# A change to a kernel

A Trainium2 kernel in raw Bass. Each change is traced through the code before it is run; then its result is given, and at the end why.

## The inputs

The reference program's inputs, by name, type and shape:

~~~text
x: float32 [4, 256, 256]
ctx_2048: float32 [4, 256, 256]
mask_BxS2_bk0: bool [4, 256]
L0_attn_Wq: float32 [256, 2048]
L0_attn_bq: float32 [2048]
L0_attn_Wk: float32 [256, 512]
L0_attn_bk: float32 [512]
L0_attn_Wv: float32 [256, 512]
L0_attn_bv: float32 [512]
L0_attn_Wo: float32 [2048, 256]
L0_attn_bo: float32 [256]
L0_ffn_c_fc: float32 [256, 1024]
L0_ffn_c_proj: float32 [256, 1024]
L1_attn_w_q: float32 [256, 256]
L1_attn_w_k: float32 [256, 256]
L1_attn_w_v: float32 [256, 256]
L1_attn_w_o: float32 [256, 256]
L1_xattn_wq: float32 [256, 256]
L1_xattn_bq: float32 [256]
L1_xattn_wkv: float32 [512, 256]
L1_xattn_bkv: float32 [512]
L1_xattn_wp: float32 [256, 256]
L1_xattn_bp: float32 [256]
L1_ffn_w1: float32 [1024, 256]
L1_ffn_b1: float32 [1024]
L1_ffn_w2: float32 [256, 1024]
L1_ffn_b2: float32 [256]
L2_attn_Wq: float32 [256, 256]
L2_attn_Wk: float32 [64, 256]
L2_attn_Wv: float32 [64, 256]
L2_attn_Wo: float32 [256, 256]
L2_ffn_router_w: float32 [8, 256]
L2_ffn_w1: float32 [8, 256, 64]
L2_ffn_w2: float32 [8, 64, 256]
L2_ffn_w3: float32 [8, 256, 64]
L3_attn_W_in: float32 [256, 1024]
L3_attn_conv_w: float32 [512, 1, 3]
L3_attn_conv_b: float32 [512]
L3_attn_W_x: float32 [512, 160]
L3_attn_W_dt: float32 [128, 512]
L3_attn_b_dt: float32 [512]
L3_attn_A_log: float32 [512, 16]
L3_attn_D: float32 [512]
L3_attn_W_out: float32 [512, 256]
L3_xattn_ln_w: float32 [256]
L3_xattn_ln_b: float32 [256]
L3_xattn_wq: float32 [2048, 256]
L3_xattn_wq_scale: float32 []
L3_xattn_q_in_scale: float32 [256]
L3_xattn_wqx: float32 [2048, 256]
L3_xattn_wqx_scale: float32 []
L3_xattn_qx_in_scale: float32 [256]
L3_xattn_wk: float32 [1024, 256]
L3_xattn_wk_scale: float32 []
L3_xattn_k_in_scale: float32 [256]
L3_xattn_wv: float32 [1024, 256]
L3_xattn_wv_scale: float32 []
L3_xattn_v_in_scale: float32 [256]
L3_xattn_w_kv_x: float32 [2048, 256]
L3_xattn_qln_w: float32 [128]
L3_xattn_qln_b: float32 [128]
L3_xattn_kln_w: float32 [128]
L3_xattn_kln_b: float32 [128]
L3_xattn_qxln_w: float32 [128]
L3_xattn_qxln_b: float32 [128]
L3_xattn_kxln_w: float32 [128]
L3_xattn_kxln_b: float32 [128]
L3_xattn_wproj: float32 [256, 4096]
L3_xattn_proj_w_scale: float32 []
L3_xattn_proj_in_scale: float32 []
L3_xattn_proj_smooth: float32 [4096]
L3_ffn_norm_w: float32 [256]
L3_ffn_router_w: float32 [32, 256]
L3_ffn_w1: float32 [32, 256, 256]
L3_ffn_w2: float32 [32, 128, 256]
L3_ffn_sg: float32 [256, 256]
L3_ffn_su: float32 [256, 256]
L3_ffn_sd: float32 [256, 256]
~~~

## The kernel

This version passes the check below. Parts that the changes do not touch are left out, as marked.

~~~python
from contextlib import ExitStack
import numpy as np
import concourse.bass as bass
from concourse import mybir
F32 = mybir.dt.float32
BF16 = mybir.dt.bfloat16
I32 = mybir.dt.int32
I16 = mybir.dt.int16
U8 = mybir.dt.uint8
ALU = mybir.AluOpType
ACT = mybir.ActivationFunctionType
AX = mybir.AxisListType
B, S, D, NT = 4, 256, 256, 8
# ... lines 14 to 21 stand in the diff
        self.sems, self.own, self.handle = sems, own, handle
        self.count = dict.fromkeys(self.ENGINES, 0)
        self.reached = {e: {} for e in self.ENGINES}
        self.transfers = 0
        self.flip = 0
    def wait(self, eng, waits):
        for w in waits:
            if w is None:
                continue
            if isinstance(w, list):
                self.wait(eng, w)
# ... lines 33 to 36 left out
    def put(self, eng, fn, *waits, inc=True):
        self.wait(eng, waits)
        if inc:
            self.count[eng] += 1
        if eng == self.own:
            ins = fn(self.handle)
            if inc:
                ins.then_inc(self.sems[eng], 1)
        return (eng, self.count[eng])
    def pe(self, fn, *waits, inc=True):
        return self.put("pe", fn, *waits, inc=inc)
    def dve(self, fn, *waits):
        return self.put("dve", fn, *waits)
    def act(self, fn, *waits):
        return self.put("act", fn, *waits)
    def pool(self, fn, *waits):
        return self.put("pool", fn, *waits)
    def dma(self, dst, src, *waits):
        return self.dmas([(dst, src)], *waits)
    def dmas(self, pairs, *waits):
# ... lines 57 to 59 left out
        if self.own == "sp":
            for dst, src in pairs:
                self.handle.dma_start(dst, src).then_inc(self.sems[name], 16)
# ... lines 63 to 65 left out
    def gate(self, tokens):
        for e in self.ENGINES:
            self.wait(e, tokens)
    def mm(self, out, pairs, *waits, start=True, stop=True, check=True):
        n = len(pairs)
        for i, (l, r) in enumerate(pairs):
            t = self.pe(lambda e, l=l, r=r, i=i: e.matmul(out, l, r, start=start and i == 0,
                                                          stop=stop and i == n - 1,
                                                          skip_group_check=not check),
                        *(waits if i == 0 else ()), inc=i == n - 1)
        return t
    def tr(self, out, in_, ident, *waits, inc=True):
        return self.pe(lambda e: e.transpose(out, in_, ident), *waits, inc=inc)
    def copy(self, out, in_, *waits, eng=None):
        if eng is None:
            self.flip ^= 1
            eng = "act" if self.flip else "dve"
        if eng == "act":
# ... lines 84 to 104 stand in the diff
        out[name] = (at, n)
        at += n
    return out, at
PARAMS = [("ident", 128), ("mask", 128), ("bq0", 16), ("bk0", 4), ("bv0", 512), ("bo0", 256),
# ... lines 109 to 115 stand in the diff
           ("wq1x", 512), ("wk1x", 1024), ("wv1x", 512), ("wp1x", 512),
# ... lines 117 to 123 stand in the diff
    def __init__(self, mem, dram, out, q, first, last):
        self.dram, self.out, self.q = dram, out, q
        self.X, self.C, self.Cb, self.Z, self.W, self.K = mem[0:6]
        self.banks = Ring(mem[6:14])
        self.ident = self.C[:, 0:128]
        self.identb = self.Cb[:, 0:128]
        self.maskb = self.Cb[:, 128:256]
        self.mhalf = self.Z[:, 0:1]
        self.loads()
        stages = [self.l0_attn, self.l0_xattn, self.l0_ffn, self.l1_attn, self.l1_xattn, self.l1_ffn,
                  self.l2_attn, self.l2_xattn, self.l2_ffn, self.l3_attn, self.l3_xattn, self.l3_ffn]
        for n in range(last):
            if n >= first:
                self.mark = q.all_so_far()
                q.gate(self.mark)
                stages[n]()
            self.after_stage(n)
        done = [q.dma(self.out[t * 128:(t + 1) * 128, :], self.x(t), self.xt[t]) for t in range(NT)]
        q.gate(done)
    def x(self, t):
        return self.X[:, t * 256:(t + 1) * 256]
    def p(self, name, rows=128):
        at, n = PL[name]
        return self.C[0:rows, at:at + n]
    def w(self, name):
# ... lines 149 to 162 stand in the diff
            a = a.rearrange("p (a b) -> p a b", b=shape[1])
        if len(shape) == 3:
            a = a.rearrange("p (a b c) -> p a b c", b=shape[1], c=shape[2])
        return a
    def load_w(self, name, at, *waits):
        n = dict(WEIGHTS)[name]
        self.wat[name] = (at, n)
        self.wt[name] = self.q.dma(self.W[:, at:at + n], self.dram[name], *waits)
        return at + n
    def loads(self):
        q = self.q
        self.wat, self.wt = {}, {}
        xv = self.dram["x"].rearrange("(t p) d -> t p d", p=128)
        self.xt = [q.dma(self.x(t), xv[t]) for t in range(NT)]
        self.t_par = q.dma(self.C[:, :], self.dram["params"])
        at = 0
        for name in ("Wq0", "Wk0", "Wv0", "Wo0", "cfc", "cproj", "wq1", "wk1", "wv1", "wo1",
                     "wq1x", "wk1x", "wv1x", "wp1x", "w11", "w21"):
            at = self.load_w(name, at)
        t0 = q.dve(lambda e: e.memset(self.Z[:, 0:1], -0.5))
        t1 = q.dve(lambda e: e.tensor_copy(self.identb, self.ident), self.t_par)
        t2 = q.dve(lambda e: e.tensor_copy(self.maskb, self.C[:, 128:256]), self.t_par)
        self.consts = [t0, t1, t2, self.t_par]
        q.gate(self.consts)
    def after_stage(self, n):
        done = self.q.all_so_far() + list(self.wt.values())
        if n == 2:
            at = 0
# ... lines 191 to 197 stand in the diff
            at = 0
            for name in ("wproj", "wkx3"):
                at = self.load_w(name, at, done)
    def moments(self, src, n, eps, st, mv, rstd, *waits):
        q = self.q
        c = (n + 511) // 512
        for i in range(c):
            t = q.dve(lambda e, i=i: e.bn_stats(st[:, i * 6:i * 6 + 6], src[:, i * 512:min(n, i * 512 + 512)]), *waits)
        t = q.dve(lambda e: e.bn_aggr(mv, st[:, 0:6 * c]), t)
# ... lines 207 to 225 stand in the diff
        b = self.banks.take()
        ps = b.ap[:, :] if dt == F32 else b.ap[:, :].bitcast(dt)
        idn = self.ident if dt == F32 else self.identb
        for k in range(n):
            t = q.tr(ps[:, k * 128:(k + 1) * 128], src[:, k * 128:(k + 1) * 128], idn,
                     *(waits if k == 0 else ()), b.free if k == 0 else None, inc=k == n - 1)
        self.t_flip = t
        t = q.copy(dst, ps[:, 0:n * 128].rearrange("p (k n) -> p k n", k=n), t, *free, eng=eng)
        b.release(t)
        return t
    def exps(self, item, causal, sums):
# ... lines 237 to 239 left out
        P, st = self.ring_p.take(), self.ring_s.take()
        item["P"], item["st"] = P, st
        if causal:
            cuts = [(0, 128), (128, 384)]
            t = q.mm(b.ap[:, 0:128], [(qa[:, 0:128], ka[:, 0:128]), (self.identb, self.maskb)], b.free, *item["waits"])
            q.mm(b.ap[:, 128:256], [(qa[:, 128:256], ka[:, 0:128])])
            t = q.mm(b.ap[:, 256:384], [(qa[:, 128:256], ka[:, 128:256]), (self.identb, self.maskb)])
        else:
            cuts = [(0, 256), (256, 512)]
            q.mm(b.ap[:, 0:256], [(qa[:, 0:128], ka)], b.free, *item["waits"])
# ... lines 250 to 252 left out
        if causal:
            for a, (c0, c1) in enumerate(cuts):
                tm = q.dve(lambda e, a=a, c0=c0, c1=c1: e.tensor_reduce(nm[:, a:a + 1], b.ap[:, c0:c1], AX.X, ALU.max,
                                                                        negate=True), t, st.free)
        else:
            tm = q.dve(lambda e: e.tensor_reduce(nm, b.ap[:, :].rearrange("p (a k) -> p a k", a=2), AX.X, ALU.max,
# ... lines 259 to 273 left out
    def flip_p(self, item, causal):
        q = self.q
        P, b, T = item["P"], self.banks.take(), self.ring_t.take()
        item["T"] = T
        cols = [(0, 0), (128, 128), (256, 256)] if causal else [(0, 0), (256, 128), (128, 256), (384, 384)]
        for i, (c0, c1) in enumerate(cols):
            t = q.tr(b.ap[:, c1:c1 + 128], P.ap[:, c0:c0 + 128], self.ident, item["t"], b.free if i == 0 else None,
# ... lines 281 to 302 stand in the diff
            t = self.q.mm(b.ap[:, 0:256], [(v(item, k), T.ap[:, k * 256:(k + 1) * 256]) for k in range(2)],
                          item["tT"], b.free, *item["vwaits"])
            T.release(t)
            b.release(done(item, b.ap[:, 0:256], t))
        return finish
    def small_values(self, causal, dv, per, v, done):
        O = {}
        def finish(item):
            h, T = item["h"], item["T"]
            if h == 0:
                O["b"] = [self.banks.take(), self.banks.take()]
            for a in range(2):
                o = O["b"][a]
                if causal:
                    blocks = [(0, 0)] if a == 0 else [(128, 0), (256, 1)]
                else:
                    blocks = [(a * 128, 0), (256 + a * 128, 1)]
                t = self.q.mm(o.ap[:, h * (dv + 1):(h + 1) * (dv + 1)],
                              [(T.ap[:, c:c + 128], v(item, k)) for c, k in blocks],
                              item["tT"], o.free if h == 0 else None, *item["vwaits"])
            T.release(t)
            if h == per - 1:
                for a in range(2):
                    O["b"][a].release(done(item["b"], a, O["b"][a].ap[:, 0:per * (dv + 1)].rearrange(
                        "p (h d) -> p h d", h=per), t))
        return finish
    def o_rows(self, dst, r, O, heads, dv, t, *waits):
# ... lines 330 to 333 left out
    def project(self, dst, pairs, fn, *waits):
        b = self.banks.take()
        ps = b.ap[:, 0:dst]
        t = self.q.mm(ps, pairs, b.free, *waits)
        t = fn(ps, t)
        b.release(t)
        return t
    def add_x(self, t, ps, tok, *waits):
        q = self.q
        self.xt[t] = q.dve(lambda e: e.tensor_tensor(self.x(t), ps, self.x(t), ALU.add), tok, self.xt[t], *waits)
        return self.xt[t]
    def axpy_x(self, t, ps, scalar, tok, *waits):
        q = self.q
        self.xt[t] = q.dve(lambda e: e.scalar_tensor_tensor(self.x(t), ps, scalar, self.x(t), ALU.mult, ALU.add),
                           tok, self.xt[t], *waits)
        return self.xt[t]
    def bias_x(self, t, row, *waits):
        q = self.q
        self.xt[t] = q.pool(lambda e: e.tensor_tensor(self.x(t), self.x(t), row, ALU.add), self.xt[t], *waits)
    def round_fp8(self, out, v, tmp, sum_, *waits, add="dve"):
        q = self.q
        wide = v.dtype == F32
        it, bits = (I32, 0x7F800000) if wide else (I16, 0x7F80)
        t = q.dve(lambda e: e.tensor_scalar(tmp.bitcast(it), v.bitcast(it), bits, None, ALU.bitwise_and), *waits)
# ... lines 358 to 396 left out
        t1 = q.dve(lambda e: e.memset(L[0:1, 32:160], 1.0))
# ... lines 398 to 404 left out
        xn, xnT = self.norm_x()
# ... lines 406 to 461 left out
        xn, xnT = self.norm_x(transposed=False)
# ... lines 463 to 479 left out
        rs = Ring([self.new(256) for _ in range(2)])
# ... lines 481 to 518 left out
        xn, xnT = self.norm_x()
        c1, c2 = self.new(2, 1024), self.new(8, 256, dt=BF16)
        c1b, tmp = self.new(2048, dt=BF16), self.new(2048)
        sm = self.new(8)
        t1 = self.ternary(c1b, self.w("cfc"), 262144.0, 1e-5, sm[:, 0:1], sm[:, 1:2], sm[:, 2:3], tmp, self.wt["cfc"],
                          summed=self.Z[:, 1:2])
        tc1 = q.pool(lambda e: e.tensor_copy(c1.rearrange("p a b -> p (a b)"), c1b), t1)
        t2 = self.ternary(c2.rearrange("p a b -> p (a b)"), self.w("cproj"), 262144.0, 1e-5, sm[:, 3:4], sm[:, 4:5],
                          sm[:, 5:6], tmp, self.wt["cproj"], t1)
# ... lines 528 to 556 left out
        def out(t, o, tok, oT, *waits):
            tt = self.flip_tile(oT.ap, o, 2, tok, free=[oT.free])
            tf = self.t_flip
            self.project(256, [(oT.ap[:, k, :], Wo[:, k, :]) for k in range(2)],
                         lambda ps, tk: self.add_x(t, ps, tk), tt, *waits)
            oT.release(self.xt[t])
            return tf
# ... lines 564 to 567 left out
        xn, xnT = self.norm_x()
# ... lines 569 to 572 left out
        t1 = [q.pool(lambda e, v=v: e.memset(v[:, :, :, 16:17], 1.0)) for v in rv]
# ... lines 574 to 576 left out
        items = []
        ends = {}
# ... lines 579 to 619 left out
        xn, xnT = self.norm_x(transposed=False)
# ... lines 621 to 626 left out
        tz = q.pool(lambda e: e.memset(wqT[:, :, :, 16:32], 0.0))
# ... lines 628 to 657 left out
        t1 = [q.pool(lambda e, v=v: e.memset(v[:, :, :, 16:17], 1.0)) for v in rv]
# ... lines 659 to 661 left out
        ends = {}
# ... lines 663 to 707 left out
        tm = self.moments(src, n, 1e-5, st[:, 0:12], st[:, 12:14], st[:, 14:15], *waits)
# ... lines 709 to 711 left out
        t2 = q.dve(lambda e: e.reciprocal(sc[:, 1:2], sc[:, 0:1]), tr)
        t2 = q.dve(lambda e: e.tensor_scalar(sc[:, 1:2], sc[:, 1:2], 127.0, None, ALU.mult), t2)
# ... lines 714 to 718 left out
        xn, xnT = self.norm_x(transposed=False)
        w1, w2 = self.new(2, 1024, dt=BF16), self.new(8, 256, dt=BF16)
        tmp, sm = self.new(2048), self.new(8)
        t1 = self.ternary(w1.rearrange("p a b -> p (a b)"), self.w("w11"), 262144.0, 1e-8, sm[:, 0:1], sm[:, 1:2],
                          sm[:, 2:3], tmp, self.wt["w11"])
        t2 = self.ternary(w2.rearrange("p a b -> p (a b)"), self.w("w21"), 262144.0, 1e-8, sm[:, 3:4], sm[:, 4:5],
                          sm[:, 5:6], tmp, self.wt["w21"], t1)
        st, sc = self.new(NT, 2, 16), self.new(NT, 2, 4)
# ... lines 727 to 766 left out
        xn, xnT = self.norm_x()
# ... lines 768 to 772 left out
        t1 = [q.pool(lambda e, v=v: e.memset(v[:, :, :, 8:9], 1.0)) for v in rv]
# ... lines 774 to 776 left out
        ends = {}
# ... lines 778 to 817 left out
    def l2_xattn(self):
# ... lines 819 to 822 left out
        cv = ctx.rearrange("p (t d) -> p t d", t=8)
# ... lines 824 to 826 left out
        xn, xnT = self.norm_x()
        m, mm, va = self.new(4, 256), self.new(4, 256), self.new(4)
        tm = q.dve(lambda e: e.tensor_copy(m.rearrange("p a b -> p (a b)"), mk8), tk8)
        tm2 = q.dve(lambda e: e.tensor_scalar(mm, m, 1.0, 1.0e30, ALU.subtract, ALU.mult), tm)
        tva = q.dve(lambda e: e.tensor_reduce(va, m, AX.X, ALU.max), tm)
        rs = Ring([self.new(256) for _ in range(2)])
        rP = Ring([self.new(256) for _ in range(2)])
        rT = Ring([self.new(2, 128) for _ in range(2)])
        st = self.new(NT, 4)
        for t in range(NT):
# ... lines 837 to 843 left out
            ts = q.dve(lambda e, Sm=Sm, b=b: e.tensor_tensor(Sm.ap, Sm.ap, mm[:, b, :], ALU.add), ts, tm2)
# ... lines 845 to 849 left out
            tr = q.dve(lambda e, t=t, b=b: e.tensor_tensor(st[:, t, 3:4], st[:, t, 2:3], va[:, b:b + 1], ALU.mult), tr, tva)
# ... lines 851 to 859 left out
        ext, rep, m8, sel = s.ap[:, 0:n], s.ap[:, 48:48 + n], s.ap[:, 96:104], s.ap[:, 104:112]
        ex, sm = s.ap[:, 112:112 + E], s.ap[:, 152:154]
        t0 = q.dve(lambda e: e.tensor_copy(ext[:, 0:E], ps), tok, s.free)
        tr = t0
        t = q.dve(lambda e: e.max(m8, ext[:, 0:E]), t0)
        t1 = q.dve(lambda e: e.tensor_copy(sel[:, 0:k], m8[:, 0:k]), t)
# ... lines 866 to 876 left out
        aps = [self.new(160) for _ in range(2)]
# ... lines 878 to 884 left out
    def l2_ffn(self):
        q = self.q
        self.area()
        xn, xnT = self.norm_x()
# ... lines 889 to 896 left out
        ring = self.top_ring(8, 2)
        gate = self.new(NT, 8)
# ... lines 899 to 906 left out
        tb = [q.pool(lambda e, k=k: e.tensor_copy(xb[:, k, :], xnT[:, k, :]), self.t_xnT) for k in range(2)]
# ... lines 908 to 911 left out
        th = {}
        for c in range(2):
            cs = slice(c * 512, (c + 1) * 512)
            for i in range(4):
                b1, b3 = self.banks.take(), self.banks.take()
                v, g, u = r1.take(), re.take(), r3.take()
                t1 = q.mm(b1.ap[:, :], [(w1[:, k, i * 128:(i + 1) * 128], xb[:, k, cs]) for k in range(2)], tb, wb["te1"], b1.free)
                t3 = q.mm(b3.ap[:, :], [(w3[:, k, i * 128:(i + 1) * 128], xb[:, k, cs]) for k in range(2)], wb["te3"], b3.free)
                t1 = q.act(lambda e: e.activation(v.ap, b1.ap[:, :], ACT.Copy), t1, v.free)
# ... lines 921 to 934 left out
            for t in range(4 * c, 4 * c + 4):
                for pair in ((0, 2), (1, 3), (4, 6), (5, 7)):
# ... lines 937 to 941 left out
                    tk = q.act(lambda e: e.activation(o.ap, b.ap[:, :], ACT.Copy), tk, o.free)
                    b.release(tk)
                    for n, x in enumerate(pair):
                        self.axpy_x(t, o.ap[:, n * 256:(n + 1) * 256], gate[:, t, x:x + 1], tk, tg[t])
# ... lines 946 to 1054 stand in the diff
        sc6 = self.p("scal")
        hw = self.p("hw")
        small = self.new(64)
# ... lines 1058 to 1069 left out
        r8 = [Ring([self.new(512, dt=BF16) for _ in range(2)]) for _ in range(2)]
        r16 = Ring([self.new(512, dt=BF16) for _ in range(2)])
        rs32 = Ring([self.new(512) for _ in range(2)])
# ... lines 1073 to 1079 stand in the diff
        def prep(b):
            bt = batches[b] = dict(xs=rxs.take(), ctx=rctx.take(), txs=[], users=[])
            bt["tc"] = q.dma(bt["ctx"].ap, cdram[:, :, b * 256:(b + 1) * 256], self.mark, bt["ctx"].free)
            ln = rln.take()
            tl = []
            def tile(a):
                t = 2 * b + a
                X, Y = rx.take(), rx2.take()
# ... lines 1088 to 1123 left out
        def unit_a(u):
# ... lines 1125 to 1131 left out
            U = units[u] = dict(bank=bk)
# ... lines 1133 to 1160 left out
        def unit_b1(u):
# ... lines 1162 to 1165 left out
            U = units[u]
# ... lines 1167 to 1179 left out
        def unit_b2(u):
            if u % 4 == 3:
                return
            U = units[u]
# ... lines 1184 to 1191 left out
        def unit_c(u):
# ... lines 1193 to 1208 left out
            else:
                dst, free = g["Q"].ap[:, :, (j - 1) * 128:j * 128], g["Q"].free
                wc, bc = hws[:, 2 * cross:2 * cross + 1], hws[:, 2 * cross + 1:2 * cross + 2]
# ... lines 1212 to 1216 left out
        def finish(it):
            s, g = it["s"], groups[it["s"] // 4]
            cross, h = s // 16 % 2, s % 16
            i, b, T = s % 4, self.banks.take(), it["T"]
            t = q.mm(b.ap[:, 0:256], [(g["V"].ap[:, k, (i // 2) * 128:(i // 2 + 1) * 128], T.ap[:, k * 256:(k + 1) * 256])
                                      for k in range(2)], it["tT"], b.free, *g["tv"])
            T.release(t)
            if i == 3:
                g["V"].release(t)
            if s % 2 == 0:
                pairs[s // 2] = dict(y=r8[0].take(), t=[])
            P = pairs[s // 2]
            y = P["y"]
            col = rsm[:, 16 * cross + h:16 * cross + h + 1]
            t = q.act(lambda e: e.activation(y.ap[:, (s % 2) * 256:(s % 2 + 1) * 256], b.ap[:, 0:256], ACT.Copy, scale=col),
                      t, y.free, t_s)
            b.release(t)
            P["t"].append(t)
        def quant_pair(n):
            P = pairs[n]
# ... lines 1237 to 1241 left out
        def out_pair(n):
            P = pairs.pop(n)
# ... lines 1244 to 1247 left out
            for i in range(2):
                for a in range(2):
                    t = q.mm(bo.ap[:, a * 256:(a + 1) * 256],
                             [(P["o"].ap[:, i * 256 + a * 128:i * 256 + (a + 1) * 128], wproj[:, 2 * w + i, :])],
                             P["t"], self.wt["wproj"], bo.free if w == 0 else None,
                             start=w == 0 and i == 0 and a == 0, stop=w == 15 and i == 1, check=False)
            P["o"].release(t)
            if w == 15:
# ... lines 1256 to 1262 stand in the diff
        items = {}
        for s in range(-LEAD, N + 6):
            if s >= 0 and s % 32 == 6 and s // 32 < 3:
                todo = prep(s // 32 + 1)
# ... lines 1267 to 1270 left out
            if 0 <= s < N:
                g, i = groups[s // 4], s % 4
                items[s] = dict(s=s, q=g["Q"].ap[:, i, :], k=g["K"].ap[:, i // 2, :], waits=g["tq"])
# ... lines 1274 to 1290 left out
    def l3_ffn(self):
# ... lines 1292 to 1294 left out
        at = 22800
        for name in ("sg", "su", "sd"):
            at = self.load_w(name, at, done)
        slots = Ring([self.W[:, i * 768:(i + 1) * 768] for i in range(28)])
# ... lines 1299 to 1307 left out
        xn, xnT = self.norm_x(transposed=False)
        fT = self.new(2, 1024)
        st = self.new(NT, 4)
        rx = Ring([self.new(256) for _ in range(2)])
        ring = self.top_ring(32, 4)
        gate = self.new(NT, 32)
        rw = self.p("rw3").rearrange("p (k e) -> p k e", k=2)
        tf, tg = [], []
        for t in range(NT):
            X = rx.take()
# ... lines 1318 to 1339 left out
        rs = Ring([self.new(512) for _ in range(2)])
# ... lines 1341 to 1356 left out
        last = None
        for e in range(32):
            s, te = experts[e]
            w1 = s.ap[:, 0:512].rearrange("p (k n) -> p k n", k=2)
            for c in range(2):
# ... lines 1362 to 1365 left out
                last = (lambda e=e, c=c, a=a, ta=ta, s=s: experts_out(e, c, a, ta, s.ap[:, 512:768]))
# ... lines 1367 to 1371 left out
        for c in range(2):
            cs = slice(c * 512, c * 512 + 512)
            parts = [swiglu(lambda k, i=i: sg[:, k, i * 128:(i + 1) * 128], lambda k, i=i: su[:, k, i * 128:(i + 1) * 128],
                            cs, self.wt["sg"], self.wt["su"]) for i in range(2)]
            for t in range(4 * c, 4 * c + 4):
                self.project(256, [(parts[i][0].ap[:, (t % 4) * 128:(t % 4 + 1) * 128], sd[:, i, :]) for i in range(2)],
                             lambda ps, tok, t=t: self.add_x(t, ps, tok), parts[0][1], parts[1][1], self.wt["sd"])
# ... lines 1379 to 1385 left out
def cols(v):
# ... lines 1387 to 1391 left out
def layout(i):
    a = {k: np.asarray(v) for k, v in i.items()}
    f = np.float32
    par = {
# ... lines 1396 to 1405 left out
        "ins": np.concatenate([cols(a[f"L3_xattn_{n}_in_scale"]) for n in ("q", "qx", "k", "v")], 1),
        "smooth": cols(a["L3_xattn_proj_smooth"]),
        "hw": np.concatenate([a[f"L3_xattn_{n}_{c}"].reshape(128, 1) for n in ("qln", "kln", "qxln", "kxln")
                              for c in "wb"], 1),
# ... lines 1410 to 1415 stand in the diff
    w = {
        "Wq0": a["L0_attn_Wq"], "Wk0": a["L0_attn_Wk"], "Wv0": a["L0_attn_Wv"], "Wo0": a["L0_attn_Wo"],
        "cfc": a["L0_ffn_c_fc"], "cproj": a["L0_ffn_c_proj"].T,
        "wq1": padded(a["L1_attn_w_q"], 16, 16), "wk1": padded(a["L1_attn_w_k"], 16, 16), "wv1": a["L1_attn_w_v"],
        "wo1": a["L1_attn_w_o"],
        "wq1x": a["L1_xattn_wq"], "wk1x": padded(a["L1_xattn_wkv"][:256].T, 16, 16), "wv1x": a["L1_xattn_wkv"][256:].T,
        "wp1x": a["L1_xattn_wp"],
        "w11": a["L1_ffn_w1"].T, "w21": a["L1_ffn_w2"].T,
        "wq2": q2.reshape(256, 1024), "wk2": padded(a["L2_attn_Wk"].T, 8, 8), "wv2": a["L2_attn_Wv"].T,
# ... lines 1425 to 1431 stand in the diff
        "m2": a["L3_ffn_w2"].transpose(1, 0, 2).reshape(128, -1),
        "sg": a["L3_ffn_sg"], "su": a["L3_ffn_su"], "sd": a["L3_ffn_sd"],
    }
# ... lines 1435 to 1443 left out
def program(nc, dram, out, first=0, last=12):
    with ExitStack() as ctx:
        mem = [ctx.enter_context(nc.sbuf_tensor(n, [128, c], dt)) for n, c, dt in
               (("X", 2048, F32), ("C", PCOLS, F32), ("Cb", 256, BF16), ("Z", 8, F32), ("W", WCOLS, F32), ("K", WKCOLS, F32))]
        mem += [ctx.enter_context(nc.psum_tensor(f"ps{i}", [128, 512], F32)) for i in range(8)]
# ... lines 1449 to 1454 left out
        def _(e):
            Net(mem, dram, out, Queues(sems, "sp", e), first, last)
        @block.tensor
        def _(e):
            Net(mem, dram, out, Queues(sems, "pe", e), first, last)
        @block.vector
        def _(e):
            Net(mem, dram, out, Queues(sems, "dve", e), first, last)
        @block.scalar
        def _(e):
            Net(mem, dram, out, Queues(sems, "act", e), first, last)
        @block.gpsimd
        def _(e):
            Net(mem, dram, out, Queues(sems, "pool", e), first, last)
def kernel(**inputs):
# ... lines 1470 to 1473 left out
    dram = {k[3:]: nc.dram_tensor(k, v.shape, mybir.dt.from_np(v.dtype), kind="ExternalInput").ap()
# ... lines 1475 to 1479 left out
~~~

## The check

Each version is built for the chip and then run in the instruction-level simulator with its race detector on. The run must end, and the outputs must be finite and agree with the reference within bounds. A version can fail by a data race, a semaphore race, a deadlock, NaN or inf, wrong values, a read of memory that it has not written, or a refusal by the build. The simulator fills memory that was never written with NaN and refuses most reads of bytes that still belong to an earlier tile. The race detector takes semaphore waits and drains, with what follows from them, as order. Queue order serves between TensorE's matmuls and transposes, except in the row-tile case below; on another engine it does not order a compute instruction's write after an earlier compute instruction's read, whatever the distance. It also counts as data races, when nothing orders them, two engines on one PSUM bank and 32-partition quadrant, reads included; two matmuls from different row tiles of one tiling mode into one bank and quadrant; and two Pool instructions in which different Q7 cores both read or both write the same 16 partitions, the cores being counted from each operand's start partition. A wait on an engine's compute instruction covers its earlier compute instructions. Most reads of SBUF or PSUM bytes last written under another tensor's name are refused, padding included.

## Change 1, to the kernel above

~~~diff
--- before.py
+++ after.py
@@ -14,8 +14,8 @@
 RND = 12582912.0
 NEG = -1.0e30
 PAD = -3.0e38
-WCOLS = 24848
-WKCOLS = 23100
+WCOLS = 25088
+WKCOLS = 22820
 class Queues:
     ENGINES = ("pe", "dve", "act", "pool", "sp")
     def __init__(self, sems, own=None, handle=None):
@@ -84,21 +84,18 @@
             return self.act(lambda e: e.activation(out, in_, ACT.Copy), *waits)
         return self.dve(lambda e: e.tensor_copy(out, in_), *waits)
 class Slot:
-    def __init__(self, ap):
-        self.ap, self.free, self.held = ap, [], False
+    def __init__(self, ap, idle):
+        self.ap, self.free, self.idle = ap, [], idle
     def release(self, *tokens):
-        self.free, self.held = list(tokens), False
+        self.free = list(tokens)
+        self.idle.append(self)
 class Ring:
     def __init__(self, aps):
-        self.slots, self.at = [Slot(a) for a in aps], 0
+        self.idle = []
+        self.slots = [Slot(a, self.idle) for a in aps]
+        self.idle += self.slots
     def take(self):
-        for _ in self.slots:
-            s = self.slots[self.at]
-            self.at = (self.at + 1) % len(self.slots)
-            if not s.held:
-                s.held = True
-                return s
-        raise RuntimeError("ring: no free slot")
+        return self.idle.pop(0)
 def param_layout(shapes):
     at, out = 0, {}
     for name, n in shapes:
@@ -109,7 +106,7 @@
           ("bq1", 4), ("bk1", 4), ("bv1", 256), ("bp1", 256), ("b1f", 1024), ("b2f", 256),
           ("convw", 12), ("convb", 4), ("bdt", 4), ("Alog", 64), ("Dd", 4),
           ("lnw", 2), ("lnb", 2), ("ins", 8), ("smooth", 32), ("hw", 8), ("scal", 6),
-          ("normw", 2), ("rw3", 64), ("rw2", 16)]
+          ("normw", 2), ("rw3", 64), ("rw2", 16), ("sel", 32)]
 PL, PCOLS = param_layout(PARAMS)
 WEIGHTS = [("Wq0", 4096), ("Wk0", 1024), ("Wv0", 1024), ("Wo0", 4096), ("cfc", 2048), ("cproj", 2048),
            ("wq1", 1024), ("wk1", 1024), ("wv1", 512), ("wo1", 512),
@@ -117,7 +114,7 @@
            ("w11", 2048), ("w21", 2048),
            ("wq2", 2048), ("wk2", 512), ("wv2", 128), ("wo2", 512),
            ("e1", 1024), ("e3", 1024), ("e2", 1024),
-           ("Win", 2048), ("Wx", 640), ("Wdt", 512), ("Wout", 1024),
+           ("Win", 2048), ("Wx", 896), ("Wdt", 512), ("Wout", 1024),
            ("wq3", 4096), ("wqx3", 4096), ("wk3", 2048), ("wv3", 2048), ("wkx3", 2048), ("wvx3", 2048),
            ("wproj", 8192), ("m1", 16384), ("m2", 8192), ("sg", 512), ("su", 512), ("sd", 512)]
 class Net:
@@ -149,14 +146,19 @@
         return self.W[:, self.wat[name][0]:self.wat[name][0] + self.wat[name][1]]
     def wk(self, name, k):
         return self.w(name).rearrange("p (k n) -> p k n", k=k)
-    def area(self, start=0):
-        self.kat = start
-    def new(self, *shape, dt=F32):
+    def area(self, start=0, spare=()):
+        self.kat, self.spare = start, spare
+    def new(self, *shape, dt=F32, spare=False):
         n = int(np.prod(shape))
         cols = n if dt == F32 else (n + 1) // 2
-        a = self.K[:, self.kat:self.kat + cols]
-        self.kat += cols
-        assert self.kat <= WKCOLS, self.kat
+        if spare:
+            at, end = self.spare
+            a, self.spare = self.W[:, at:at + cols], (at + cols, end)
+            assert at + cols <= end
+        else:
+            a = self.K[:, self.kat:self.kat + cols]
+            self.kat += cols
+            assert self.kat <= WKCOLS, self.kat
         if dt != F32:
             a = a.bitcast(dt)
         if len(shape) == 2:
@@ -191,7 +193,7 @@
             for name in ("wq2", "wk2", "wv2", "wo2", "e1", "e3", "e2", "Win", "Wx", "Wdt", "Wout"):
                 at = self.load_w(name, at, done)
         if n == 5:
-            at = 10512
+            at = 10752
             for name in ("wq3", "wqx3", "wk3", "wv3", "wvx3"):
                 at = self.load_w(name, at, done)
         if n == 9:
@@ -207,19 +209,20 @@
         t2 = q.pool(lambda e: e.tensor_scalar(rstd, mv[:, 1:2], eps, None, ALU.add), t)
         t2 = q.pool(lambda e: e.tensor_tensor(rstd, rstd, self.mhalf, ALU.pow), t2)
         return [t, t2]
-    def norm_x(self, transposed=True):
-        q = self.q
-        xn = self.new(NT, 256)
+    def norm_x(self, transposed=True, keep=True):
+        q = self.q
+        xn = self.new(NT if keep else 2, 256)
         xnT = self.new(2, 1024) if transposed else None
         st, mv, rs = self.new(NT, 6), self.new(NT, 2), self.new(NT)
         self.t_xn, self.t_xnT = [], []
         for t in range(NT):
             tm = self.moments(self.x(t), 256, 1e-5, st[:, t, :], mv[:, t, :], rs[:, t:t + 1], self.xt[t])
-            tx = q.dve(lambda e, t=t: e.tensor_scalar(xn[:, t, :], self.x(t), mv[:, t, 0:1], rs[:, t:t + 1],
-                                                      ALU.subtract, ALU.mult), tm)
+            xt = xn[:, t if keep else t % 2, :]
+            tx = q.dve(lambda e, t=t, xt=xt: e.tensor_scalar(xt, self.x(t), mv[:, t, 0:1], rs[:, t:t + 1], ALU.subtract,
+                                                             ALU.mult), tm, None if keep or t < 2 else self.t_xnT[t - 2])
             self.t_xn.append(tx)
             if transposed:
-                self.t_xnT.append(self.flip_tile(xnT[:, :, t * 128:(t + 1) * 128], xn[:, t, :], 2, tx))
+                self.t_xnT.append(self.flip_tile(xnT[:, :, t * 128:(t + 1) * 128], xt, 2, tx))
         return xn, xnT
     def flip_tile(self, dst, src, n, *waits, eng=None, dt=F32, free=()):
         q = self.q
@@ -281,22 +284,25 @@
                      inc=i == len(cols) - 1)
         P.release(t)
         n = 128 * len(cols)
-        t = q.copy(T.ap[:, 0:n], b.ap[:, 0:n], t, T.free)
+        t = q.copy(T.ap[:, 0:n], b.ap[:, 0:n], t, T.free, eng=self.turner)
         b.release(t)
         item["tT"] = t
-    def attend(self, items, causal, sums, finish):
-        n = len(items)
-        for i in range(n + 2):
+    def attend(self, items, causal, sums, finish, side=None):
+        n, f, v = len(items), self.lag_f, self.lag_v
+        for i in range(n + v):
+            for s in (side or {}).get(i, ()):
+                s()
             if i < n:
                 self.exps(items[i], causal, sums)
-            if 1 <= i <= n:
-                self.flip_p(items[i - 1], causal)
-            if i >= 2:
-                finish(items[i - 2])
-    def attend_rings(self, turned=3):
-        self.ring_p = Ring([self.new(512) for _ in range(3)])
-        self.ring_t = Ring([self.new(512) for _ in range(turned)])
-        self.ring_s = Ring([self.new(8) for _ in range(4)])
+            if f <= i < n + f:
+                self.flip_p(items[i - f], causal)
+            if i >= v:
+                finish(items[i - v])
+    def attend_rings(self, f=1, v=2, turner=None):
+        self.turner, self.lag_f, self.lag_v = turner, f, v
+        self.ring_p = Ring([self.new(512) for _ in range(f + 2)])
+        self.ring_t = Ring([self.new(512) for _ in range(v - f + 1)])
+        self.ring_s = Ring([self.new(8) for _ in range(f + 3)])
     def big_values(self, v, done):
         def finish(item):
             b, T = self.banks.take(), item["T"]
@@ -946,109 +952,174 @@
                     o.release(self.xt[t])
     def l3_attn(self):
         q = self.q
-        self.area()
-        xn, xnT = self.norm_x()
+        self.area(spare=(0, 6272))
+        xn, xnT = self.norm_x(keep=False)
         Win, Wx, Wdt, Wout = self.wk("Win", 2), self.wk("Wx", 4), self.w("Wdt"), self.wk("Wout", 4)
-        A = self.new(64)
+        A, sel = self.new(64), self.new(32, dt=BF16)
         tA = q.act(lambda e: e.activation(A, self.p("Alog"), ACT.Exp))
         tA = q.dve(lambda e: e.tensor_scalar(A, A, -1.0, None, ALU.mult), tA)
+        t_sel = q.dve(lambda e: e.tensor_copy(sel, self.p("sel")))
         Av = A.rearrange("p (i s) -> p i s", i=4)
         cw = self.p("convw").rearrange("p (i k) -> p i k", i=4)
-        start = self.kat
-        xp = self.new(4, 2, 258)
-        self.kat = start
-        dtu = self.new(4, 512)
-        self.kat = start + 2064
-        xc, zs, dt = self.new(4, 512), self.new(4, 512), self.new(4, 512)
-        dti, bc = self.new(512), self.new(512)
-        bB, bC = self.new(4, 512), self.new(4, 512)
-        rA, rB, rH, rY = (Ring([self.new(512) for _ in range(2)]) for _ in range(4))
-        ends = []
-        for half in range(2):
-            cs = slice(half * 512, half * 512 + 512)
-            tx = self.t_xnT[4 * half:4 * half + 4]
-            tz = q.pool(lambda e: e.memset(xp[:, :, :, 0:1], 0.0), ends)
-            tz2 = q.pool(lambda e: e.memset(xp[:, :, :, 257:258], 0.0), ends)
-            txc, tzs = [], []
-            for i in range(4):
-                tp = self.project(512, [(Win[:, k, i * 128:(i + 1) * 128], xnT[:, k, cs]) for k in range(2)],
-                                  lambda ps, t, i=i: q.act(lambda e: e.activation(
-                                      xp[:, i, :, 1:257], ps.rearrange("p (b n) -> p b n", b=2), ACT.Copy), t, ends),
-                                  tx, self.wt["Win"])
-                cv = xc[:, i, :].rearrange("p (b n) -> p b n", b=2)
-                t = q.dve(lambda e, i=i, cv=cv: e.tensor_scalar(cv, xp[:, i, :, 0:256], cw[:, i, 0:1],
-                                                                self.p("convb")[:, i:i + 1], ALU.mult, ALU.add), tp, tz, ends)
-                for k in (1, 2):
-                    t = q.dve(lambda e, i=i, k=k, cv=cv: e.scalar_tensor_tensor(
-                        cv, xp[:, i, :, k:k + 256], cw[:, i, k:k + 1], cv, ALU.mult, ALU.add), t, tz2)
-                tc = q.act(lambda e, i=i: e.activation(xc[:, i, :], xc[:, i, :], ACT.Silu), t)
-                txc.append(tc)
-                tzs.append(self.project(512, [(Win[:, k, 512 + i * 128:512 + (i + 1) * 128], xnT[:, k, cs])
-                                              for k in range(2)],
-                                        lambda ps, t, i=i: q.act(lambda e: e.activation(zs[:, i, :], ps, ACT.Silu), t, ends),
-                                        tx))
-            td = self.project(512, [(Wx[:, i, 0:128], xc[:, i, :]) for i in range(4)],
-                              lambda ps, t: q.dve(lambda e: e.tensor_copy(dti, ps), t, ends), txc, self.wt["Wx"])
+        H = [dict(xc=self.new(4, 512), dt=self.new(4, 512), dtu=self.new(4, 512), bc=self.new(512, dt=BF16), txc=[], tdu=[])
+             for _ in range(2)]
+        rxp = Ring([self.new(2, 258) for _ in range(2)])
+        for sl in rxp.slots:
+            sl.free = [q.pool(lambda e, sl=sl, c=c: e.memset(sl.ap[:, :, c:c + 1], 0.0)) for c in (0, 257)]
+        dti = Ring([self.new(512, spare=True)])
+        rA, rB, rH = (Ring([self.new(512, spare=True) for _ in range(3)]) for _ in range(3))
+        rY = Ring([self.new(2, 512, spare=n == 0) for n in range(3)])
+        rbc = Ring([self.new(2, 512) for _ in range(4)])
+        def conv(h, i):
+            hf, cs = H[h], slice(h * 512, h * 512 + 512)
+            xp = rxp.take()
+            tp = self.project(512, [(Win[:, k, i * 128:(i + 1) * 128], xnT[:, k, cs]) for k in range(2)],
+                              lambda ps, t: q.act(lambda e: e.activation(
+                                  xp.ap[:, :, 1:257], ps.rearrange("p (b n) -> p b n", b=2), ACT.Copy), t, xp.free),
+                              self.t_xnT[4 * h:4 * h + 4], self.wt["Win"])
+            cv = hf["xc"][:, i, :].rearrange("p (b n) -> p b n", b=2)
+            t = q.dve(lambda e: e.tensor_scalar(cv, xp.ap[:, :, 0:256], cw[:, i, 0:1], self.p("convb")[:, i:i + 1],
+                                                ALU.mult, ALU.add), tp)
+            for k in (1, 2):
+                t = q.dve(lambda e, k=k: e.scalar_tensor_tensor(cv, xp.ap[:, :, k:k + 256], cw[:, i, k:k + 1], cv, ALU.mult,
+                                                                ALU.add), t)
+            xp.release(t)
+            hf["txc"].append(q.act(lambda e: e.activation(hf["xc"][:, i, :], hf["xc"][:, i, :], ACT.Silu), t))
+        def x_dbl(h):
+            hf, D, r = H[h], dti.take(), rA.take()
+            xc, bc, r = hf["xc"], hf["bc"], r
+            hf["dti"] = D
+            hf["td"] = self.project(512, [(Wx[:, i, 0:128], xc[:, i, :]) for i in range(4)],
+                                    lambda ps, t: q.dve(lambda e: e.tensor_copy(D.ap, ps), t, D.free), hf["txc"], self.wt["Wx"])
             b = self.banks.take()
-            t = q.mm(b.ap[0:32, :], [(Wx[:, i, 128:160], xc[:, i, :]) for i in range(4)], b.free)
-            tbc = q.dve(lambda e, b=b: e.tensor_copy(bc[0:32, :], b.ap[0:32, :]), t, ends)
-            b.release(tbc)
-            tdu = []
-            for i in range(4):
-                v, w = dt[:, i, :], rA.take()
-                u, l = rB.take(), rH.take()
-                tv = self.project(512, [(Wdt[:, i * 128:(i + 1) * 128], dti)],
-                                  lambda ps, t, v=v, i=i: q.dve(lambda e: e.tensor_scalar(
-                                      v, ps, self.p("bdt")[:, i:i + 1], None, ALU.add), t, ends), td, self.wt["Wdt"])
-                t = q.dve(lambda e, v=v, w=w: e.scalar_tensor_tensor(w.ap, v, -1.0, v, ALU.mult, ALU.min), tv, w.free)
-                t = q.act(lambda e, w=w: e.activation(w.ap, w.ap, ACT.Exp), t)
-                t1 = q.dve(lambda e, w=w, u=u: e.tensor_scalar(u.ap, w.ap, 1.0, None, ALU.add), t, u.free)
-                tl = q.act(lambda e, u=u, l=l: e.activation(l.ap, u.ap, ACT.Ln), t1, l.free)
-                t = q.dve(lambda e, w=w, u=u: e.scalar_tensor_tensor(u.ap, u.ap, -1.0, w.ap, ALU.add, ALU.subtract), t1, tl)
-                t = q.dve(lambda e, u=u, l=l: e.tensor_tensor(l.ap, l.ap, u.ap, ALU.subtract), t, tl)
-                t = q.dve(lambda e, v=v, l=l: e.scalar_tensor_tensor(v, v, 0.0, l.ap, ALU.max, ALU.add), t)
-                w.release(t), u.release(t), l.release(t)
-                tdu.append(q.pool(lambda e, i=i, v=v: e.tensor_tensor(dtu[:, i, :], v, xc[:, i, :], ALU.mult), t, txc, tz, tz2))
-            ty = [self.banks.take() for _ in range(4)]
-            prev_b = []
-            for s0 in range(0, 16, 4):
-                tb = {}
-                for s in range(s0, s0 + 4):
-                    for n, (dst, row) in enumerate(((bB, s), (bC, 16 + s))):
-                        sel = self.C[0:32, row:row + 1].to_broadcast([32, 128])
-                        tb[s, n] = self.project(512, [(sel, bc[0:32, :])],
-                                                lambda ps, t, dst=dst, s=s: q.copy(dst[:, s - s0, :], ps, t, prev_b, ends,
-                                                                                   eng="act"), tbc)
-                for i in range(4):
-                    for s in range(s0, s0 + 4):
-                        a, bu, h, y = rA.take(), rB.take(), rH.take(), rY.take()
-                        ta = q.act(lambda e, a=a, i=i, s=s: e.activation(a.ap, dt[:, i, :], ACT.Exp, scale=Av[:, i, s:s + 1]),
-                                   tdu[i], tA, a.free)
-                        tu = q.pool(lambda e, bu=bu, i=i, s=s: e.tensor_tensor(bu.ap, dtu[:, i, :], bB[:, s - s0, :], ALU.mult),
-                                    tb[s, 0], tdu[i], bu.free)
-                        for bb in range(2):
-                            c2 = slice(bb * 256, bb * 256 + 256)
-                            th = q.dve(lambda e, h=h, a=a, bu=bu, c2=c2: e.tensor_tensor_scan(
-                                h.ap[:, c2], a.ap[:, c2], bu.ap[:, c2], 0.0, ALU.mult, ALU.add), ta, tu, h.free)
-                        a.release(th), bu.release(th)
-                        tp = q.pool(lambda e, h=h, y=y, s=s: e.tensor_tensor(y.ap, h.ap, bC[:, s - s0, :], ALU.mult),
-                                    th, tb[s, 1], y.free)
-                        h.release(tp)
-                        prev_b = [tp]
-                        tm = q.mm(ty[i].ap[:, :], [(self.ident, y.ap)], tp, ty[i].free if s == 0 else None,
-                                  start=s == 0, stop=s == 15)
-                        y.release(tm)
-            to = []
-            for i in range(4):
-                t = q.dve(lambda e, i=i: e.scalar_tensor_tensor(xc[:, i, :], xc[:, i, :], self.p("Dd")[:, i:i + 1],
-                                                                ty[i].ap[:, :], ALU.mult, ALU.add), tm, tdu)
-                ty[i].release(t)
-                to.append(q.dve(lambda e, i=i: e.tensor_tensor(xc[:, i, :], xc[:, i, :], zs[:, i, :], ALU.mult), t, tzs))
-            for a in range(4):
-                t = 4 * half + a
-                self.project(256, [(xc[:, i, a * 128:(a + 1) * 128], Wout[:, i, :]) for i in range(4)],
-                             lambda ps, tok, t=t: self.add_x(t, ps, tok), to, self.wt["Wout"])
-            ends = [self.xt[4 * half + a] for a in range(4)] + [tm, to[-1]]
+            t = q.mm(b.ap[0:96, :], [(Wx[:, i, 128:224], xc[:, i, :]) for i in range(4)], b.free)
+            t = q.dve(lambda e: e.tensor_copy(bc[0:96, :], b.ap[0:96, :]), t)
+            for p0 in (32, 64):
+                t2 = q.dve(lambda e, p0=p0: e.tensor_tensor(r.ap[p0:p0 + 32, :], b.ap[p0:p0 + 32, :], bc[p0:p0 + 32, :],
+                                                            ALU.subtract), t, r.free)
+                t2 = q.dve(lambda e, p0=p0: e.tensor_copy(bc[p0:p0 + 32, :], r.ap[p0:p0 + 32, :]), t2)
+            b.release(t2)
+            t2 = q.dve(lambda e: e.tensor_tensor(r.ap[64:96, :], r.ap[64:96, :], bc[64:96, :], ALU.subtract), t2)
+            hf["tbc"] = q.dve(lambda e: e.tensor_copy(bc[64:96, :], r.ap[64:96, :]), t2)
+            r.release(hf["tbc"])
+        def steps(h, i):
+            hf = H[h]
+            v, w, u, l = hf["dt"][:, i, :], rA.take(), rB.take(), rH.take()
+            tv = self.project(512, [(Wdt[:, i * 128:(i + 1) * 128], hf["dti"].ap)],
+                              lambda ps, t: q.dve(lambda e: e.tensor_scalar(v, ps, self.p("bdt")[:, i:i + 1], None, ALU.add), t),
+                              hf["td"], self.wt["Wdt"])
+            if i == 3:
+                hf["dti"].release(tv)
+            t = q.dve(lambda e: e.scalar_tensor_tensor(w.ap, v, -1.0, v, ALU.mult, ALU.min), tv, w.free)
+            t = q.act(lambda e: e.activation(w.ap, w.ap, ACT.Exp), t)
+            t1 = q.dve(lambda e: e.tensor_scalar(u.ap, w.ap, 1.0, None, ALU.add), t, u.free)
+            tl = q.act(lambda e: e.activation(l.ap, u.ap, ACT.Ln), t1, l.free)
+            t = q.dve(lambda e: e.scalar_tensor_tensor(u.ap, u.ap, -1.0, w.ap, ALU.add, ALU.subtract), t1, tl)
+            t = q.dve(lambda e: e.tensor_tensor(l.ap, l.ap, u.ap, ALU.subtract), t, tl)
+            t = q.dve(lambda e: e.scalar_tensor_tensor(v, v, 0.0, l.ap, ALU.max, ALU.add), t)
+            w.release(t), u.release(t), l.release(t)
+            hf["tdu"].append(q.pool(lambda e: e.tensor_tensor(hf["dtu"][:, i, :], v, hf["xc"][:, i, :], ALU.mult), t,
+                                    hf["txc"][i]))
+        def spread(h, s):
+            hf, sl = H[h], rbc.take()
+            for n in range(2):
+                r = 16 * n + s
+                t = self.project(512, [(sel[0:96, r:r + 1].to_broadcast([96, 128]), hf["bc"][0:96, :])],
+                                 lambda ps, t, n=n: q.act(lambda e: e.activation(sl.ap[:, n, :], ps, ACT.Copy), t, sl.free),
+                                 hf["tbc"], t_sel)
+            hf[s] = (sl, t, [])
+        items = [(h, s, i) for h in range(2) for s0 in range(0, 16, 2) for i in range(4) for s in (s0, s0 + 1)]
+        live = {}
+        def feed(n):
+            h, s, i = items[n]
+            hf, it = H[h], live.setdefault(n, {})
+            if s == 0:
+                hf.setdefault("ty", []).append(self.banks.take())
+            a, bu = it["a"], it["bu"] = rA.take(), rB.take()
+            it["ta"] = q.act(lambda e: e.activation(a.ap, hf["dt"][:, i, :], ACT.Exp, scale=Av[:, i, s:s + 1]),
+                             hf["tdu"][i], tA, a.free)
+            it["tu"] = q.pool(lambda e: e.tensor_tensor(bu.ap, hf["dtu"][:, i, :], hf[s][0].ap[:, 0, :], ALU.mult),
+                              hf[s][1], hf["tdu"][i], bu.free)
+        def scan(n):
+            it = live[n]
+            a, bu, st = it["a"], it["bu"], rH.take()
+            it["st"] = st
+            for b in range(2):
+                c2 = slice(b * 256, b * 256 + 256)
+                t = q.dve(lambda e, c2=c2: e.tensor_tensor_scan(st.ap[:, c2], a.ap[:, c2], bu.ap[:, c2], 0.0, ALU.mult,
+                                                                ALU.add), it["ta"], it["tu"], st.free)
+            a.release(t), bu.release(t)
+            it["t"] = t
+        def read(n):
+            h, s, i = items[n]
+            hf, it = H[h], live[n]
+            if s % 2 == 0:
+                it["y"] = rY.take()
+            else:
+                it["y"], it["t0"] = live[n - 1]["y"], live[n - 1]["t"]
+            it["t"] = q.put("dve" if s % 2 else "pool", lambda e: e.tensor_tensor(
+                it["y"].ap[:, s % 2, :], it["st"].ap, hf[s][0].ap[:, 1, :], ALU.mult), it["t"], hf[s][1], it["y"].free)
+            it["st"].release(it["t"])
+            hf[s][2].append(it["t"])
+            if i == 3:
+                hf[s][0].release(*hf[s][2])
+        def total(n):
+            h, s, i = items[n]
+            if s % 2 == 0:
+                return
+            hf, it = H[h], live.pop(n)
+            live.pop(n - 1)
+            y, ty = it["y"], hf["ty"][i]
+            t = q.dve(lambda e: e.tensor_tensor(y.ap[:, 0, :], y.ap[:, 0, :], y.ap[:, 1, :], ALU.add), it["t"], it["t0"])
+            t = q.mm(ty.ap[:, :], [(self.ident, y.ap[:, 0, :])], t, ty.free if s == 1 else None, start=s == 1, stop=s == 15)
+            y.release(t)
+            if s == 15:
+                xc = hf["xc"][:, i, :]
+                t = q.dve(lambda e: e.scalar_tensor_tensor(xc, xc, self.p("Dd")[:, i:i + 1], ty.ap[:, :], ALU.mult, ALU.add),
+                          t, hf["tdu"])
+                ty.release(t)
+                hf.setdefault("tD", []).append(t)
+        def gate(h, i):
+            hf, cs, z = H[h], slice(h * 512, h * 512 + 512), rY.take()
+            tz = self.project(512, [(Win[:, k, 512 + i * 128:512 + (i + 1) * 128], xnT[:, k, cs]) for k in range(2)],
+                              lambda ps, t: q.act(lambda e: e.activation(z.ap[:, 0, :], ps, ACT.Silu), t, z.free))
+            xc = hf["xc"][:, i, :]
+            t = q.pool(lambda e: e.tensor_tensor(xc, xc, z.ap[:, 0, :], ALU.mult), tz, hf["tD"][i])
+            z.release(t)
+            hf.setdefault("to", []).append(t)
+        def out(h, a):
+            t = 4 * h + a
+            self.project(256, [(H[h]["xc"][:, i, a * 128:(a + 1) * 128], Wout[:, i, :]) for i in range(4)],
+                         lambda ps, tok: self.add_x(t, ps, tok), H[h]["to"], self.wt["Wout"])
+        def front(h):
+            return [*(lambda i=i: conv(h, i) for i in range(4)), lambda: x_dbl(h), *(lambda i=i: steps(h, i) for i in range(4)),
+                    lambda: (spread(h, 0), spread(h, 1))]
+        def back(h):
+            return [*(lambda i=i: gate(h, i) for i in range(4)), *(lambda a=a: out(h, a) for a in range(4))]
+        for f in front(0):
+            f()
+        todo, N = front(1), 128
+        last = todo.pop()
+        for n in range(N + 3):
+            h, m = divmod(n, 64)
+            if todo and n % 4 == 2:
+                todo.pop(0)()
+            if n == 63:
+                last()
+            if n == 72:
+                todo = back(0)
+            if n < N:
+                feed(n)
+                if m % 8 in (3, 5) and m < 56:
+                    spread(h, m // 8 * 2 + 2 + (m % 8) // 5)
+            if 1 <= n < N + 1:
+                scan(n - 1)
+            if 2 <= n < N + 2:
+                read(n - 2)
+            if n >= 3:
+                total(n - 3)
+        for f in todo + back(1):
+            f()
     def l3_xattn(self):
         q = self.q
         self.area()
@@ -1073,7 +1144,7 @@
         rcat = Ring([self.new(512) for _ in range(3)])
         st2, mv2, rs2 = self.new(2 * NT, 6), self.new(2 * NT, 2), self.new(2 * NT)
         rQ, rK, rV = Ring([self.new(4, 256) for _ in range(3)]), Ring([self.new(2, 256) for _ in range(3)]), Ring([self.new(2, 256) for _ in range(3)])
-        self.attend_rings(2)
+        self.attend_rings(turner="act")
         rst = Ring([self.new(40) for _ in range(4)])
         rtok = Ring([self.new(512) for _ in range(3)])
         groups, units, batches = {}, {}, {}
@@ -1256,7 +1327,7 @@
                 for a in range(2):
                     tf = self.axpy_x(2 * b + a, bo.ap[:, a * 256:(a + 1) * 256], pw, t, t_s)
                 bo.release(tf)
-        LEAD, N = 7, 128
+        LEAD, N = 8, 128
         todo = []
         for f in prep(0):
             f()
@@ -1410,6 +1481,7 @@
         "scal": np.concatenate([rows(a["L3_xattn_" + n]) for n in
                                 ("wq_scale", "wqx_scale", "wk_scale", "wv_scale", "proj_in_scale", "proj_w_scale")], 1),
         "normw": cols(a["L3_ffn_norm_w"]), "rw3": fold(a["L3_ffn_router_w"].T), "rw2": fold(a["L2_ffn_router_w"].T),
+        "sel": np.tile(np.eye(32, dtype=f), (4, 1)),
     }
     q2 = np.zeros((256, 8, 4, 32), f)
     q2[:, :, :, :8] = a["L2_attn_Wq"].T.reshape(256, 2, 4, 4, 8).transpose(0, 1, 3, 2, 4).reshape(256, 8, 4, 8)
@@ -1425,7 +1497,7 @@
         "wo2": a["L2_attn_Wo"].T,
         "e1": a["L2_ffn_w1"].transpose(1, 0, 2).reshape(256, 512), "e3": a["L2_ffn_w3"].transpose(1, 0, 2).reshape(256, 512),
         "e2": a["L2_ffn_w2"].reshape(512, 256),
-        "Win": a["L3_attn_W_in"], "Wx": a["L3_attn_W_x"], "Wdt": a["L3_attn_W_dt"], "Wout": a["L3_attn_W_out"],
+        "Win": a["L3_attn_W_in"], "Wx": np.concatenate([a["L3_attn_W_x"], a["L3_attn_W_x"][:, 128:], a["L3_attn_W_x"][:, 128:]], 1), "Wdt": a["L3_attn_W_dt"], "Wout": a["L3_attn_W_out"],
         "wq3": a["L3_xattn_wq"].T, "wqx3": a["L3_xattn_wqx"].T, "wk3": a["L3_xattn_wk"].T, "wv3": a["L3_xattn_wv"].T,
         "wkx3": a["L3_xattn_w_kv_x"][:1024].T, "wvx3": a["L3_xattn_w_kv_x"][1024:].T, "wproj": a["L3_xattn_wproj"].T,
         "m1": a["L3_ffn_w1"].reshape(32, 2, 128, 256).transpose(2, 0, 1, 3).reshape(128, -1),
~~~

### Trace

1. Hunks in order.
 - Constants: `WCOLS` 24848 to 25088, `WKCOLS` 23100 to 22820.
 - `Slot`/`Ring`: the cyclic scan with `held` becomes an `idle` list, first released, first taken.
 - `PARAMS` gains `("sel", 32)`; `Wx` grows from 640 to 896 columns.
 - `area`/`new`: an optional `spare` range inside W.
 - `after_stage(5)` starts at 10752.
 - `norm_x(keep=False)`: xn becomes two tiles.
 - `flip_p`, `attend`, `attend_rings`: lags and an engine choice.
 - `l3_attn` is rewritten around rings and a 128-item pipeline.
 - `l3_xattn`: `attend_rings(turner="act")`, `LEAD` 8.
 - `layout`: `sel`, and three copies of Wx's last 32 columns.

2. Space in W. Stage 2 loads 2048+512+128+512+3072 = 6272, then Win to 8320, Wx (896) to 9216, Wdt to 9728, Wout to 10752. That matches `at = 10752`. Adding 4096+4096+3·2048 = 14336 gives 25088, exactly `WCOLS`. The first load list ends at 24064. SBUF columns change by +240 −280 +32 = −8, so the total shrinks.

3. Spare range (0, 6272): dti 512, nine 512-column slots 4608, one rY slot 1024, sum 6144. It fits. Does it overwrite live weights? It holds wq2 to e2, used by stages 6 to 8, and `q.gate(self.mark)` precedes stage 9. The load of wproj at 0 waits on `done = self.q.all_so_far()`.

4. K in `l3_attn`: xn 512, xnT 2048, statistics 72, A 64 and sel 16 give 2712. H adds 2·(6144+256) to 15512, rxp 1032 to 16544, two rY slots 2048 to 18592, rbc 4096 to 22688. The bound is 22820. `attend_rings(2)` and the new default both give P 3, T 2, S 4, so `l3_xattn` keeps its size there. Other users lose one 512 slot. The remaining sizes of other stages are in lines left out.

5. Ring change. An empty list would raise in `pop(0)`, and a double release would hand one slot out twice. Printed releases occur once per take: `T.release(t)`, `P["o"].release(t)`, and `g["V"].release(t)` only at i == 3. Some releases are in lines left out.

6. Attend lags: at trip i, `flip_p(i-1)` takes a T while T(i-2) is held, and `finish(i-2)` then frees it. Two T slots suffice. P holds two of three.

7. `norm_x(keep=False)`: tile 2 writes xn[0] again. Its write waits `self.t_xnT[t - 2]`, the copy token that itself follows the transposes reading xn[0]. The WAR is ordered.

8. `conv`: the pool memsets of columns 0 and 257 are in `sl.free`. ACT waits `xp.free`, and DVE waits `tp`, so the zeros reach DVE transitively. Reuse waits the last DVE token. The ACT write covers only 1:257, so the zeros survive.

9. `x_dbl`: Wx columns 128:224 give 96 rows holding the 32 B/C rows three times. Row block 0 holds bf16(v). Block 32 becomes bf16(v−hi). Block 64 gets the second residual. Each DVE step waits the one before (`t`, then `t2`). Each has one PSUM input, with starts at 32 or 64 matching across operands. `b.release(t2)` names a DVE copy after all three PSUM reads. The one-hot `sel` column r has ones at rows r, 32+r and 64+r, so `spread` sums the three parts back to near fp32. Both matmul operands are bf16, and PE waits `tbc` and `t_sel`.

10. rbc occupancy: s=0,1 held; n=3 takes s=2 and n=5 takes s=3, four held. `read` of items 6 and 7 at n=8, 9 frees two; n=11, 13 take s=4,5. The last are m=51, 53 for s=14,15. At n=63 `last()` takes two while 14 and 15 are held: four. These are freed at n=64, 65, before n=67.
 Does the release cover pool's read of `[:, 0, :]` in `feed`? For odd s the token is DVE's read after a scan that waited `tu`; for even s it is a later pool instruction. Both cover it.

11. rA, rB: before `feed(n)` one is held, so `steps` or `x_dbl` fits; after feed two are held. rH likewise peaks at two. rY: `read(2k+2)` makes two held, then `total(2k+1)` frees one; `gate` at an even n finds one held. dti: taken at n=18 for half 1, after `steps(0, 3)` released it.

12. Schedule of `todo`: front(1) has nine jobs after the pop, at n=2, 6, …, 34, so `steps(1, 3)` precedes `feed(64)`. back(0) begins at n=74; `total(63)` ran at n=66, so all four `tD` exist. back(1) follows item 127's total at n=130.

13. Banks: half 0 takes four at n=0, 2, 4, 6 and frees them at n=60, 62, 64, 66; half 1 takes at 64, 66, 68, 70. At n=64 three are held, at most five with a transient. Every new write waits `b.free`, and the first accumulation waits `ty.free` at s == 1. `start=s == 1, stop=s == 15` brackets eight matmuls per bank.

14. Cross-engine hazards. y half 0 is written by pool and half 1 by DVE; `total` waits `it["t"]` and `it["t0"]`. The matmul token then covers both halves for reuse. The D term overwrites xc after `hf["tdu"]` (pool reads) and a PE token later than the xc matmuls. `gate` waits ACT's z and `tD[i]`; `out` waits `to`. `add_x` on DVE depends on PE work downstream of every norm read of that tile, so its WAR is ordered.

15. Deadlock: every wait names a token issued earlier in the one common program order, so no cycle can form.

16. `LEAD` 8: the loop shape is in lines left out. Rings rQ, rK, rV have three groups; the printed lines neither confirm nor refute a fourth group being held.

17. Weighing: no printed line shows a fault. The riskiest new access is the reuse of rbc slots written by ACT while pool and DVE read them, closed by `hf[s][0].release(*hf[s][2])` together with the scan's wait on `it["tu"]`. The residual risk is the left-out code under the new ring, `LEAD` 8 and the smaller K. The forecast is a pass.

Verdict before the run: it passes the check (chance of passing: 80 in 100).

### Result

The version passed the check.

## Why change 1 passed

A near version was refused by the build:

~~~text
AssertionError: ran out of SBUF while allocating tensor K (dt.float32[128, 23100]); need 92400B, have 91328B (base=138016, top=229344)
  line 1550, in kernel: program(nc, dram, out)
  line 1519, in program: mem = [ctx.enter_context(nc.sbuf_tensor(n, [128, c], dt)) for n, c, dt in
~~~

From that version to this one:

~~~diff
--- before.py
+++ after.py
@@ -16,5 +16,5 @@
 PAD = -3.0e38
 WCOLS = 25088
-WKCOLS = 23100
+WKCOLS = 22820
 class Queues:
     ENGINES = ("pe", "dve", "act", "pool", "sp")
@@ -967,8 +967,7 @@
         for sl in rxp.slots:
             sl.free = [q.pool(lambda e, sl=sl, c=c: e.memset(sl.ap[:, :, c:c + 1], 0.0)) for c in (0, 257)]
-        dti = Ring([self.new(512)])
-        rz = Ring([self.new(512) for _ in range(2)])
+        dti = Ring([self.new(512, spare=True)])
         rA, rB, rH = (Ring([self.new(512, spare=True) for _ in range(3)]) for _ in range(3))
-        rY = Ring([self.new(2, 512) for _ in range(3)])
+        rY = Ring([self.new(2, 512, spare=n == 0) for n in range(3)])
         rbc = Ring([self.new(2, 512) for _ in range(4)])
         def conv(h, i):
@@ -1082,9 +1081,9 @@
                 hf.setdefault("tD", []).append(t)
         def gate(h, i):
-            hf, cs, z = H[h], slice(h * 512, h * 512 + 512), rz.take()
+            hf, cs, z = H[h], slice(h * 512, h * 512 + 512), rY.take()
             tz = self.project(512, [(Win[:, k, 512 + i * 128:512 + (i + 1) * 128], xnT[:, k, cs]) for k in range(2)],
-                              lambda ps, t: q.act(lambda e: e.activation(z.ap, ps, ACT.Silu), t, z.free))
+                              lambda ps, t: q.act(lambda e: e.activation(z.ap[:, 0, :], ps, ACT.Silu), t, z.free))
             xc = hf["xc"][:, i, :]
-            t = q.pool(lambda e: e.tensor_tensor(xc, xc, z.ap, ALU.mult), tz, hf["tD"][i])
+            t = q.pool(lambda e: e.tensor_tensor(xc, xc, z.ap[:, 0, :], ALU.mult), tz, hf["tD"][i])
             z.release(t)
             hf.setdefault("to", []).append(t)
~~~

The place most likely to break is memory: the double-buffered `l3_attn` needs more columns than K can have. The near version's message gives the limit. K may take 91328 B, and 23100 columns are 92400 B. With `WKCOLS = 22820` K is 91280 B, 48 B inside the limit.

The smaller K holds only because scratch moved into W. In the near version `dti`, `rz` and all of `rY` came from K. By the printed shapes that is 22688 + 512 + 1024 + 1024 = 25248 columns, so `assert self.kat <= WKCOLS` would have refused it too (not run). Here `spare=True` and `spare=n == 0` put dti, nine rA/rB/rH slots and one rY slot into `self.area(spare=(0, 6272))`: 512 + 4608 + 1024 = 6144. K ends at 22688.

Those W columns hold wq2 to e2, whose stages are over. `q.gate(self.mark)` orders every engine behind their readers, and the later load of `wproj` waits on `done`.

Dropping `rz` makes `gate` borrow from rY. At an even n one slot is held, so three suffice. `z.free` and `z.release(t)` order the reuse.

The deciding rule is the allocator's limit, from the message, together with the code's own assertions.

On a chip. No chip run of this version is shown, and a pass in the simulator leaves that open.

The trace in hindsight. The forecast was right. Steps 2 to 4 decided the space question: 25088, 6144 of 6272 and 22688 of 22820 all recount. Step 2 compared columns (−8) only. The message allows the byte sum: 91280 of 91328.

Step 9 is false in "Each DVE step waits the one before (`t`, then `t2`)". The subtract for `p0=64` waits `t` and `r.free`, not the preceding `t2`. It is harmless, because it touches rows 64 to 96 only and reads the finished first copy. "Each has one PSUM input" is also false: the copies from `r.ap` to `bc` and the last subtract read only SBUF. No DVE step there has more than one PSUM input, so this is harmless too.

Steps 10 to 13 recount correctly for slots, banks and the job schedule.

Steps 4, 5 and 16 left other stages' K sizes, unseen releases and `LEAD` 8 open because of left-out lines. The pass settles them for the checker.

To carry over. When a rewrite adds buffers near the SBUF limit, add up the tensors in bytes and the kernel's own suballocations in columns. For scratch placed over old weights, find the wait behind their last reader and the wait before the next load into that range.
